# A change to a kernel

A Trainium2 kernel in raw Bass. Each change is traced through the code before it is run; then its result is given, and at the end why.

## The inputs

The reference program's inputs, by name, type and shape:

~~~text
L0_attn_x: float32 [8, 256, 256]
L0_attn_time_decay: float32 [256]
L0_attn_time_first: float32 [256]
L0_attn_time_mix_k: float32 [256]
L0_attn_time_mix_v: float32 [256]
L0_attn_time_mix_r: float32 [256]
L0_attn_Wk: float32 [256, 256]
L0_attn_Wv: float32 [256, 256]
L0_attn_Wr: float32 [256, 256]
L0_attn_Wo: float32 [256, 256]
L0_ffn_gate_w: float32 [8, 256]
L0_ffn_gate_proj: float32 [8, 176, 256]
L0_ffn_up_proj: float32 [8, 176, 256]
L0_ffn_down_proj: float32 [8, 256, 176]
L1_attn_q_w: float32 [256, 256]
L1_attn_q_b: float32 [256]
L1_attn_k_w: float32 [256, 256]
L1_attn_k_b: float32 [256]
L1_attn_v_w: float32 [256, 256]
L1_attn_v_b: float32 [256]
L1_attn_o_w: float32 [256, 256]
L1_attn_o_b: float32 [256]
L1_ffn_w1: float32 [704, 256]
L1_ffn_w2: float32 [704, 256]
L1_ffn_w3: float32 [256, 704]
~~~

## The kernel

This version passes the check below. Parts that the changes do not touch are left out, as marked.

~~~python
from contextlib import ExitStack
import concourse.bass as bass
from concourse import mybir
P = 128
F32 = mybir.dt.float32
F32R = mybir.dt.float32r
U32 = mybir.dt.uint32
ALU = mybir.AluOpType
ACT = mybir.ActivationFunctionType
AX_X = mybir.AxisListType.X
B, T, C = 8, 256, 256
KC = C // P
NT = T // P
E, F = 8, 176
FE = P // E
NCH = F // FE
HID = 704
NF = -(-HID // P)
HEAD = 16
NH = C // HEAD
HK = NH // KC
KVW = P + HK
VW = C + HK
LN_EPS = 1e-5
Z_EPS = 1e-6
GAMMA_EPS = 1e-8
LOW = -1e38
MIX, U_COL, TD_COL, QB_COL = 0, 3, 4, 5
NVEC = 6
WARM = (10, 9, 9, 10, 5, 5, 4, 5, 12, 5)
HDEPTH = 4
SDEPTH = 3
def rotating(c, depth, per_batch=NCH):
    if c >= depth:
        return depth
    back = [x for x in range(per_batch) if x % depth == c % depth][-1]
    return per_batch - back + c
def past(eng, sem, value):
    if isinstance(value, int) and value < 1:
        return
    eng.wait_ge(sem, value)
def build(nc, xT, x, vecs, rows, consts, mask, Wk, Wv, Wr, Wo, gate_w, w_gate, w_up, w_down,
          Wq3, Wk3, Wv3, Wo3, W1, W2, W3, out):
    ctx = ExitStack()
    with ctx:
        def sb(name, shape, dt=F32):
            return ctx.enter_context(nc.sbuf_tensor(name, shape, dt))
        def pb(name, shape):
            return ctx.enter_context(nc.psum_tensor(name, shape, F32))
        def sem(name):
            return ctx.enter_context(nc.semaphore(name))
# ... lines 52 to 57 left out
        gw_hi = sb("gw_hi", [P, KC, E], F32R)
        gw_lo = sb("gw_lo", [P, KC, E], F32R)
        gate_hi = sb("gate_hi", [P, KC, NCH * P], F32R)
        gate_lo = sb("gate_lo", [P, KC, NCH * P], F32R)
        up_hi = sb("up_hi", [P, KC, NCH * P], F32R)
        up_lo = sb("up_lo", [P, KC, NCH * P], F32R)
        down_hi = sb("down_hi", [P, NCH, C], F32R)
        down_lo = sb("down_lo", [P, NCH, C], F32R)
        w1q = sb("w1q", [P, KC, NF * P], F32R)
        w2q = sb("w2q", [P, KC, NF * P], F32R)
        w3q = sb("w3q", [P, NF, C], F32R)
        vec = sb("vec", [P, KC, NVEC])
        wdec = sb("wdec", [P, KC])
        qb1 = sb("qb1", [P, KC])
# ... lines 72 to 85 left out
        M = sb("M", [P, KC, 1 + T])
        AR = sb("AR", [P, 4, KC, T])
        V2 = sb("V2", [P, 2, KC, T])
        ND = sb("ND", [P, 2, KC, 1 + T])
        kS = ND[:, 0, :, 1:]
        y = V2[:, 1, :, :]
        x1 = sb("x1", [P, NT, C])
        x1k = sb("x1k", [P, NT, C])
        x1h = sb("x1h", [P, KC, T], F32R)
        x1l = sb("x1l", [P, KC, T], F32R)
        hb = sb("hb", [P, HDEPTH, T])
        hh = sb("hh", [P, SDEPTH, T], F32R)
        hl = sb("hl", [P, SDEPTH, T], F32R)
        TW = sb("TW", [P, T])
        twt = sb("twt", [P, NT, P])
        twb = sb("twb", [P, NT, P])
        lg = sb("lg", [P, NT, E])
        mx8 = sb("mx8", [P, NT, 8])
        ix8 = sb("ix8", [P, NT, 8], U32)
# ... lines 105 to 107 left out
        STAGE = KC * NCH * P
        arena = sb("arena", [P, 2 * STAGE])
        stage = [arena[:, i * STAGE:(i + 1) * STAGE] for i in range(2)]
        raw_kvr = stage[1][:, 0:3 * KC * C].rearrange("p (j k n) -> p j k n", j=3, k=KC)
        raw_att = stage[1][:, 0:4 * KC * C].rearrange("p (j k n) -> p j k n", j=4, k=KC)
        raw12 = stage[1][:, 0:2 * KC * HID].rearrange("p (j k n) -> p j k n", j=2, k=KC)
        raw3 = stage[0][:, 0:NF * C].rearrange("p (k c) -> p k c", k=NF)
        U = KC * T
        x2 = arena[:, 0:U].rearrange("p (t c) -> p t c", t=NT)
# ... lines 117 to 123 left out
        VX = 6 * U + 2 * C
        KV, FB = VX + NT * VW, VX + NT * VW + KC * KVW
# ... lines 126 to 140 left out
        G = pb("G", [P, 2, 2, T])
        D = pb("D", [P, NT, C])
        Tb = pb("Tb", [P, KC, T])
        Q = pb("Q", [P, 3, 2 * T])
        O = pb("O", [P, NT, C])
        in_vec, in_cst, in_msk, in_wo1, in_gw, in_xT, in_x = map(
            sem, ("in_vec", "in_cst", "in_msk", "in_wo1", "in_gw", "in_xT", "in_x"))
        in_kvr = [sem(f"in_w{j}") for j in "kvr"]
        kvr_hi_ok, k_lo_ok, vr_lo_ok, in_bias = map(sem, ("kvr_hi_ok", "k_lo_ok", "vr_lo_ok", "in_bias"))
        mixf_ok, mixh_ok, mixl_ok = map(sem, ("mixf_ok", "mixh_ok", "mixl_ok"))
        in_gate, in_up, in_down, in_w12, in_w3 = map(sem, ("in_gate", "in_up", "in_down", "in_w12", "in_w3"))
        in_att, out_x4, att_hi_ok, att_lo_ok = map(sem, ("in_att", "out_x4", "att_hi_ok", "att_lo_ok"))
        preset, decay_e, wdec_ok, pads_ok = map(sem, ("preset", "decay_e", "wdec_ok", "pads_ok"))
        gate_hi_ok, gate_lo_ok = sem("gate_hi_ok"), sem("gate_lo_ok")
        up_hi_ok, up_lo_ok = sem("up_hi_ok"), sem("up_lo_ok")
        down_hi_ok, down_lo_ok = sem("down_hi_ok"), sem("down_lo_ok")
        wsum_ok, gamma_ok, thr_ok, w12a_ok, w12q_ok, w3a_ok, w3q_ok = map(
            sem, ("wsum_ok", "gamma_ok", "thr_ok", "w12a_ok", "w12q_ok", "w3a_ok", "w3q_ok"))
        dx_ok, kp1_ok, vp1_ok, kvr_ok, kS_ok, vS_ok, ra_ok, M_ok = map(
            sem, ("dx_ok", "kp1_ok", "vp1_ok", "kvr_ok", "kS_ok", "vS_ok", "ra_ok", "M_ok"))
        lag_ok, ar_ok, exps_ok, ea_ok, nd_ok, t1_ok = map(
            sem, ("lag_ok", "ar_ok", "exps_ok", "ea_ok", "nd_ok", "t1_ok"))
        nd2_ok, qq_ok, ln_ok, arg_ok, sr_ok, y_ok, o1_ok = map(
            sem, ("nd2_ok", "qq_ok", "ln_ok", "arg_ok", "sr_ok", "y_ok", "o1_ok"))
        v2_ok = [sem("v2_next_ok"), sem("v2_out_ok")]
# ... lines 166 to 170 left out
        x_ok = [sem(f"x{i}_ok") for i in range(4)]
        x1k_ok, x1Tp_ok, x1h_ok, x1l_ok, gw_hi_ok, gw_lo_ok = map(
            sem, ("x1k_ok", "x1Tp_ok", "x1h_ok", "x1l_ok", "gw_hi_ok", "gw_lo_ok"))
        router_ok, lg_ok, mx_ok, ix_ok, gap_ok, tanh_ok, sel_ok, top_ok, twab_ok, twt_ok, twp_ok, tw_ok = map(
            sem, ("router_ok", "lg_ok", "mx_ok", "ix_ok", "gap_ok", "tanh_ok", "sel_ok", "top_ok", "twab_ok",
                  "twt_ok", "twp_ok", "tw_ok"))
        gu_ok, silu_ok, hu_ok, h_ok, hh_ok, hl_ok, down_ok = map(
            sem, ("gu_ok", "silu_ok", "hu_ok", "h_ok", "hh_ok", "hl_ok", "down_ok"))
        x2Tp_ok, x2h_ok, x2l_ok, x2b_ok, q_ok, k_ok, v_ok = map(
            sem, ("x2Tp_ok", "x2h_ok", "x2l_ok", "x2b_ok", "q_ok", "k_ok", "v_ok"))
        qt_ok, qe_ok, qp_ok, kt_ok, kc_ok, ke_ok, kp_ok, vx_ok = map(
            sem, ("qt_ok", "qe_ok", "qp_ok", "kt_ok", "kc_ok", "ke_ok", "kp_ok", "vx_ok"))
        kvp_ok, kvm_ok, at_ok, ze_ok, zr_ok, an_ok, anTp_ok, anh_ok, anl_ok, o3_ok = map(
            sem, ("kvp_ok", "kvm_ok", "at_ok", "ze_ok", "zr_ok", "an_ok", "anTp_ok", "anh_ok", "anl_ok", "o3_ok"))
        x3Tp_ok, x3h_ok, x3l_ok, f12_ok, th_ok, fx_ok, fh_ok, fl_ok, w3_ok = map(
            sem, ("x3Tp_ok", "x3h_ok", "x3l_ok", "f12_ok", "th_ok", "fx_ok", "fh_ok", "fl_ok", "w3_ok"))
        xT_v = xT.rearrange("(k p) (n t) -> n p k t", p=P, t=T)
        x_v = x.rearrange("n (t p) c -> n p t c", p=P)
        out_v = out.rearrange("n (t p) c -> n p t c", p=P)
        def batch_of(view, n):
            return view[bass.ds(n, 1)].rearrange("n p a b -> (n p) a b") if not isinstance(n, int) else view[n]
        def flat(w):
            return w[:, :, :].rearrange("p a b -> p (a b)")
        def chunked(w):
            return w.rearrange("(k p) d -> p k d", p=P)
        LOOP = (2, B - 2)
        def slots(eng, slot):
            for b in range(-2, LOOP[0]):
                slot(b, 0 <= b, 1 <= b, -1 <= b, True)
            with eng.Fori(*LOOP) as b:
                slot(b, True, True, True, True)
            for b in range(LOOP[1], B + 1):
                slot(b, b < B, True, b + 1 < B, b + 2 < B)
        def difference(eng):
            eng.tensor_tensor(dx[:, :, :], xs[:, :, 1:], xs[:, :, 0:T], ALU.subtract).then_inc(dx_ok, 1)
        mix_full = (M[:, :, 1:], M[:, :, 1:], dx[:, :, :])
        def mix_low(eng, j):
            eng.tensor_tensor(mix[:, 1, j % 2, :, :], mix_full[j], mix[:, 0, j % 2, :, :].bitcast(F32),
                              ALU.subtract).then_inc(mixl_ok, 1)
        def value_product(eng, i):
            eng.tensor_tensor(V2[:, i, :, :], AR[:, 1 + 2 * i, :, :], vS[:, :, :], ALU.mult).then_inc(v2_ok[i], 1)
        block = ctx.enter_context(nc.Block())
        @block.sync
        def _(sp):
# ... lines 215 to 218 left out
            sp.dma_start(cst[:, :, :], consts).then_inc(in_cst, 16)
            sp.dma_start(stage[0], w_gate).then_inc(in_gate, 16)
            def slot(b, experts, attn, rwkv, proj):
                if isinstance(b, int) and b == -2:
                    sp.wait_ge(kvr_hi_ok, 3)
                    sp.wait_ge(k_lo_ok, 1)
                    sp.wait_ge(vr_lo_ok, 2)
                    sp.dma_start(stage[1], w_up).then_inc(in_up, 16)
                    sp.wait_ge(mixf_ok, 3)
                    sp.dma_start(xs[:, :, 1:], xT_v[1]).then_inc(in_xT, 16)
# ... lines 229 to 236 left out
                        sp.wait_ge(x1Tp_ok, b + 1)
                    sp.dma_start(x1[:, :, :], batch_of(x_v, b + 1)).then_inc(in_x, 16)
                if isinstance(b, int) and b == -1:
                    sp.dma_start(gw[:, :, :], chunked(gate_w)).then_inc(in_gw, 16)
                    sp.wait_ge(gate_hi_ok, 1)
                    sp.wait_ge(gate_lo_ok, 1)
                    sp.dma_start(stage[0], w_down).then_inc(in_down, 16)
                    sp.dma_start(msk[:, :, :], mask).then_inc(in_msk, 16)
                    sp.dma_start(bias_o[:, :], rows[2:3, :].broadcast_to([P, C])).then_inc(in_msk, 16)
                    sp.wait_ge(up_hi_ok, 1)
                    sp.wait_ge(up_lo_ok, 1)
                    for j, w in enumerate((Wq3, Wk3, Wv3, Wo3)):
                        sp.dma_start(raw_att[:, j, :, :], chunked(w)).then_inc(in_att, 16)
                if isinstance(b, int) and b == 0:
                    sp.wait_ge(down_hi_ok, 1)
                    sp.wait_ge(down_lo_ok, 1)
                    full = HID // P
                    sp.dma_start(raw3[:, 0:full, :], chunked(W3[0:full * P, :])).then_inc(in_w3, 16)
                    sp.dma_start(raw3[0:HID - full * P, full, :], W3[full * P:HID, :]).then_inc(in_w3, 16)
                    sp.wait_ge(att_hi_ok, 1)
                    sp.wait_ge(att_lo_ok, 1)
                    for i, w in enumerate((W1, W2)):
                        sp.dma_start(raw12[:, i, :, :], chunked(w)).then_inc(in_w12, 16)
                    sp.wait_ge(w12q_ok, 2)
# ... lines 261 to 268 left out
        def _(pe):
            def f32_product(dst, pairs):
                for i, (l, r) in enumerate(pairs):
                    last = pe.matmul(dst, l, r, start=i == 0, stop=i == len(pairs) - 1)
                return last
            def transposes(src, dst):
                for t in range(NT):
                    for k in range(KC):
                        last = pe.transpose(dst[:, k, t * P:(t + 1) * P], src[:, t, k * P:(k + 1) * P], ident)
                return last
            def split_product(dst, pairs):
                return f32_product(dst, [p for (lh, ll), (rh, rl) in pairs for p in ((lh, rh), (lh, rl), (ll, rh))])
            def keep_clock(n):
                for _ in range(n):
                    pe.matmul(G[:, 0, 0, 0:P], ones[:, :], ones[:, :], start=True, stop=True)
            def gate_up(b, c):
                if c == 0:
                    pe.wait_ge(x1h_ok, b + 1)
                    pe.wait_ge(x1l_ok, b + 1)
                past(pe, hu_ok, NCH * b + c - 1)
                cols = slice(c * P, (c + 1) * P)
                for i, (wh, wl) in enumerate(((gate_hi, gate_lo), (up_hi, up_lo))):
                    last = f32_product(G[:, c % 2, i, :], [
                        (w[:, k, cols], xx[:, k, :]) for k in range(KC)
                        for w, xx in ((wh, x1h), (wh, x1l), (wl, x1h))])
                last.then_inc(gu_ok, 1)
            def down(b, c):
                pe.wait_ge(hl_ok, NCH * b + c + 1)
                if c == 0:
                    if isinstance(b, int) and b == 0:
                        pe.wait_ge(down_hi_ok, 1)
                        pe.wait_ge(down_lo_ok, 1)
                    past(pe, r_ok[1], b)
                s = c % SDEPTH
                for t in range(NT):
                    tok = slice(t * P, (t + 1) * P)
                    for i, (l, r) in enumerate(((hh, down_hi), (hh, down_lo), (hl, down_hi))):
                        last = pe.matmul(D[:, t, :], l[:, s, tok], r[:, c, :], start=c == 0 and t == 0 and i == 0,
                                         stop=c == NCH - 1 and i == 2, skip_group_check=True)
                last.then_inc(down_ok, 1)
            def router(b):
                for t in range(NT):
                    tok = slice(t * P, (t + 1) * P)
                    last = split_product(O[:, 0, t * E:(t + 1) * E],
                                         [((x1h[:, k, tok], x1l[:, k, tok]), (gw_hi[:, k, :], gw_lo[:, k, :]))
                                          for k in range(KC)])
                last.then_inc(router_ok, 1)
            def by_token(dst, j, t):
                tok = slice(t * P, (t + 1) * P)
                return split_product(dst, [((xh[:, k, tok], xl[:, k, tok]), (att_hi[:, j, k, :], att_lo[:, j, k, :]))
                                           for k in range(KC)])
            def project(b, j):
                pe.wait_ge(mixl_ok, 3 * (b + 2) + j + 1)
                if isinstance(b, int) and b in (-1, 0):
                    pe.wait_ge((kS_ok, vS_ok, ra_ok)[j], b + 2)
                if isinstance(b, int) and b == -2:
                    pe.wait_ge(*((k_lo_ok, 1) if j == 0 else (vr_lo_ok, j)))
                for d in range(KC):
                    cols = slice(d * P, (d + 1) * P)
                    last = split_product(Q[:, j, d * T:(d + 1) * T],
                                         [((kvr_hi[:, j, k, cols], kvr_lo[:, j, k, cols]),
                                           (mix[:, 0, j % 2, k, :], mix[:, 1, j % 2, k, :])) for k in range(KC)])
                last.then_inc((kp1_ok, vp1_ok, kvr_ok)[j], 1)
# ... lines 332 to 362 left out
            def slot(b, experts, attn, rwkv, proj):
                first = isinstance(b, int) and b == 0
                after_output = isinstance(b, int) and b == -1
                if not experts and attn:
                    pe.wait_ge(hu_ok, NCH * B)
                    keep_clock(WARM[3])
                if experts:
# ... lines 370 to 467 left out
                if first:
                    pe.wait_ge(wsum_ok, 3)
                    pe.wait_ge(lg_ok, 1)
                    pe.matmul(O[:, 0, 0:3], ones[:, :], wsum[:, :], start=True, stop=True).then_inc(gamma_ok, 1)
                if rwkv:
                    if not (experts or attn):
# ... lines 474 to 542 left out
        @block.scalar
        def _(act):
            def copy(dst, src):
                return act.activation(dst, src, ACT.Copy)
            def silu(b, c):
                act.wait_ge(gu_ok, NCH * b + c + 1)
                past(act, hl_ok, NCH * b + c + 1 - rotating(c, HDEPTH))
                act.activation(hb[:, c % HDEPTH, :], G[:, c % 2, 0, :], ACT.Silu).then_inc(silu_ok, 1)
            def h_high(b, c):
                act.wait_ge(h_ok, NCH * b + c + 1)
                past(act, down_ok, NCH * b + c + 1 - rotating(c, SDEPTH))
                copy(hh[:, c % SDEPTH, :], hb[:, c % HDEPTH, :]).then_inc(hh_ok, 1)
            def keys(b, rwkv):
                act.wait_ge(kp1_ok, b + 3)
                if rwkv:
                    act.wait_ge(t1_ok, b + 2)
                copy(kS, Q[:, 0, :].rearrange("p (k t) -> p k t", k=KC)).then_inc(kS_ok, 1)
            def mix_high(b, j):
                n = 3 * (b + 2) + j + 1
                act.wait_ge(mixf_ok, n)
                if j == 2:
                    act.wait_ge(kp1_ok, b + 3)
                copy(mix[:, 0, j % 2, :, :], mix_full[j]).then_inc(mixh_ok, 1)
            def values(b):
                act.wait_ge(vp1_ok, b + 3)
                past(act, v2_ok[0], b + 2)
                past(act, v2_ok[1], b + 2)
                copy(vS[:, :, :], Q[:, 1, :].rearrange("p (k t) -> p k t", k=KC)).then_inc(vS_ok, 1)
            def gates(b):
                act.wait_ge(kvr_ok, b + 3)
                r = Q[:, 2, :].rearrange("p (k t) -> p k t", k=KC)
                act.activation(ra[:, :, :], r, ACT.Abs)
                act.activation(rn[:, :, :], r, ACT.Relu, scale=-1.0).then_inc(ra_ok, 1)
            def exponentials(b):
                act.wait_ge(ar_ok, b + 2)
                act.activation(AR[:, :, :, :], AR[:, :, :, :], ACT.Exp).then_inc(exps_ok, 1)
            def gate_exponential(b):
                act.wait_ge(ra_ok, b + 2)
                act.activation(ra[:, :, :], ra[:, :, :], ACT.Exp, scale=-1.0).then_inc(ea_ok, 1)
            def tanh_half(b, f):
                act.wait_ge(f12_ok, NF * (b - 1) + f + 1)
                past(act, fl_ok, NF * (b - 1) + f + 1 - SDEPTH)
                act.activation(fb[:, f % SDEPTH, :], Q[:, f % 3, 0:T], ACT.Tanh, scale=0.5).then_inc(th_ok, 1)
            def f_high(b, f):
                act.wait_ge(fx_ok, NF * (b - 1) + f + 1)
                past(act, w3_ok, NF * (b - 1) + f + 1 - SDEPTH)
                copy(fh[:, f % SDEPTH, :], fb[:, f % SDEPTH, :]).then_inc(fh_ok, 1)
            def slot(b, experts, attn, rwkv, proj):
                first = isinstance(b, int) and b == 0
                if experts:
                    act.wait_ge(x_ok[0], b + 1)
                    past(act, r_ok[1], b)
                    copy(x1k[:, :, :], x1[:, :, :]).then_inc(x1k_ok, 1)
                    silu(b, 0)
                    silu(b, 1)
                if attn:
                    act.wait_ge(x2Tp_ok, b)
                    copy(xh[:, :, :], Tb[:, :, :]).then_inc(x2h_ok, 1)
                if experts:
                    act.wait_ge(gap_ok, b + 1)
# ... lines 603 to 609 left out
                if isinstance(b, int) and b == -1:
                    act.wait_ge(in_up, 16)
                    copy(flat(up_hi), stage[1]).then_inc(up_hi_ok, 1)
                    gates(b - 1)
                    gate_exponential(b)
# ... lines 615 to 617 left out
                if experts:
                    act.wait_ge(twp_ok, b + 1)
                    copy(TW[:, :], Tb[:, 0, :]).then_inc(tw_ok, 1)
                if rwkv and not (isinstance(b, int) and b < 1):
                    gate_exponential(b)
                if attn:
                    act.wait_ge(qt_ok, b)
                    act.activation(qS, qS, ACT.Exp).then_inc(qe_ok, 1)
                if experts:
                    h_high(b, 0)
                    h_high(b, 1)
                    silu(b, 3)
                if first:
                    silu(b, 4)
                    h_high(b, 2)
                    exponentials(b)
                    values(b - 1)
                    gates(b - 1)
                    gate_exponential(b)
                if proj and not (isinstance(b, int) and b < 1):
                    mix_high(b, 0)
                if experts:
                    if not first:
                        silu(b, 4)
                        h_high(b, 2)
                    h_high(b, 3)
                if attn:
                    act.wait_ge(anTp_ok, b)
                    copy(xh[:, :, :], Tb[:, :, :]).then_inc(anh_ok, 1)
                if proj and not (isinstance(b, int) and b < 0):
                    mix_high(b, 1)
                if experts:
                    silu(b, 5)
                    h_high(b, 4)
                if rwkv:
                    act.preload_act_table_set("natural_log_exp_and_others")
                    act.wait_ge(qq_ok, b + 2)
                    act.activation(AR[:, 2, :, :], AR[:, 2, :, :], ACT.Ln).then_inc(ln_ok, 1)
                if proj and not (isinstance(b, int) and b < 0):
                    mix_high(b, 2)
                if rwkv:
                    act.wait_ge(arg_ok, b + 2)
                    act.activation(AR[:, 3, :, :], AR[:, 3, :, :], ACT.Exp, scale=-1.0).then_inc(sr_ok, 1)
                if experts:
                    silu(b, 6)
                    h_high(b, 5)
                if proj and not (isinstance(b, int) and b == -1):
                    keys(b, rwkv)
                    if not (isinstance(b, int) and b < 0):
                        values(b)
                if isinstance(b, int) and b == -2:
                    act.wait_ge(in_gate, 16)
                    copy(flat(gate_hi), stage[0]).then_inc(gate_hi_ok, 1)
                if isinstance(b, int) and b == -1:
                    act.wait_ge(in_down, 16)
                    copy(flat(down_hi), stage[0]).then_inc(down_hi_ok, 1)
                if experts:
                    silu(b, 7)
                    h_high(b, 6)
                if proj and not (isinstance(b, int) and b < 0):
                    gates(b)
                if experts:
                    silu(b, 8)
                    h_high(b, 7)
                if attn:
                    act.wait_ge(x3Tp_ok, b)
                    copy(xh[:, :, :], Tb[:, :, :]).then_inc(x3h_ok, 1)
                if experts:
                    silu(b, 9)
                    h_high(b, 8)
                if attn:
                    tanh_half(b, 0)
                    tanh_half(b, 1)
                    f_high(b, 0)
                if experts:
                    silu(b, 10)
                    h_high(b, 9)
                if attn:
                    f_high(b, 1)
                    tanh_half(b, 2)
                if rwkv:
                    act.wait_ge(x1Tp_ok, b + 2)
                    copy(x1h[:, :, :], Tb[:, :, :]).then_inc(x1h_ok, 1)
                if isinstance(b, int) and b == -1:
                    keys(b, True)
                    act.wait_ge(in_att, 64)
                    copy(att_hi[:, :, :, :], raw_att).then_inc(att_hi_ok, 1)
                if attn:
                    f_high(b, 2)
                    tanh_half(b, 3)
                if experts:
                    h_high(b, 10)
                if attn:
                    f_high(b, 3)
                    tanh_half(b, 4)
                    f_high(b, 4)
                    tanh_half(b, 5)
                    f_high(b, 5)
            act.wait_ge(in_vec, 16)
            act.activation(wdec[:, :], vec[:, :, TD_COL], ACT.Exp).then_inc(decay_e, 1)
            for j in range(3):
                act.wait_ge(in_kvr[j], 16)
                copy(kvr_hi[:, j, :, :], raw_kvr[:, j, :, :]).then_inc(kvr_hi_ok, 1)
            slots(act, slot)
        @block.vector
        def _(dve):
            def add_residual(i, psum, res, dst, value):
                dve.tensor_tensor(dst, psum, res, ALU.add).then_inc(r_ok[i], 1)
                dve.wait_ge(r_ok[i], value)
                for t in range(NT):
                    last = dve.bn_stats(st[:, i, t, :], dst[:, t, :])
                last.then_inc(st_ok[i], 1)
                dve.wait_ge(preset, 4)
                dve.wait_ge(st_ok[i], value)
                for t in range(NT):
                    last = dve.bn_aggr(mv[:, i, t, :], st[:, i, t, :])
                last.then_inc(mv_ok[i], 1)
            def normalise(i, src, dst, value):
                dve.wait_ge(rs_ok[i], value)
                dve.wait_ge(mv_ok[i], value)
                for t in range(NT):
                    last = dve.tensor_scalar(dst[:, t, :], src[:, t, :], mv[:, i, t, 0:1], rs[:, i, t:t + 1],
                                             ALU.subtract, ALU.mult)
                last.then_inc(x_ok[i], 1)
            def low_transposed(hi_ok, lo_ok, value):
                dve.wait_ge(hi_ok, value)
                dve.tensor_tensor(xl[:, :, :], Tb[:, :, :], xh[:, :, :].bitcast(F32), ALU.subtract).then_inc(lo_ok, 1)
            def maxima(b):
                dve.wait_ge(mixl_ok, 3 * (b + 2) + 2)
                dve.wait_ge(kS_ok, b + 3)
                for k in range(KC):
                    last = dve.tensor_tensor_scan(M[:, k, 1:], wdec[:, k:k + 1].broadcast_to([P, T]), kS[:, k, :],
                                                  LOW, ALU.add, ALU.max)
                last.then_inc(M_ok, 1)
# ... lines 752 to 804 left out
            def gate_times_up(b, c):
                dve.wait_ge(silu_ok, NCH * b + c + 1)
                h = hb[:, c % HDEPTH, :]
                dve.tensor_tensor(h, h, G[:, c % 2, 1, :], ALU.mult).then_inc(hu_ok, 1)
            def ternary_gate(b, f):
                dve.wait_ge(th_ok, NF * (b - 1) + f + 1)
                h = fb[:, f % SDEPTH, :]
                dve.scalar_tensor_tensor(h, h, 1.0, Q[:, f % 3, T:2 * T], ALU.add, ALU.mult).then_inc(fx_ok, 1)
            def low_part(raw, hi, lo):
                return dve.tensor_tensor(lo, raw, hi.bitcast(F32), ALU.subtract)
            def quantise_sum(j):
                if j == 2:
                    dve.wait_ge(down_lo_ok, 1)
                    dve.memset(stage[0][HID % P:, (NF - 1) * C:NF * C], 0.0).then_inc(pads_ok, 1)
                    dve.wait_ge(in_w3, 32)
                    dve.wait_ge(pads_ok, 1)
                else:
                    dve.wait_ge(in_w12, 32)
                dve.tensor_reduce(wsum[:, j:j + 1], raw3 if j == 2 else raw12[:, j, :, :], mybir.AxisListType.XY,
                                  ALU.add, apply_absolute_value=True).then_inc(wsum_ok, 1)
            flat_ar = AR[:, :, :, :].rearrange("p a b c -> p (a b c)")
            def quantise_thresholds():
                dve.wait_ge(gamma_ok, 1)
                for i, s in enumerate((0.5, -0.5)):
                    last = dve.tensor_scalar(thr[:, i, :], O[:, 0, 0:3], s / (C * HID), s * GAMMA_EPS, ALU.mult,
                                             ALU.add)
                last.then_inc(thr_ok, 1)
                dve.wait_ge(thr_ok, 1)
            def quantise(j, step):
                tmp = flat_ar[:, 0:KC * HID].rearrange("p (k n) -> p k n", k=KC)
                w = (w1q, w2q)[j]
                if step == 0:
                    if j:
                        dve.wait_ge(w12q_ok, 1)
                    dve.tensor_scalar(tmp, raw12[:, j, :, :], thr[:, 1, j:j + 1], None, ALU.is_lt).then_inc(w12a_ok, 1)
                else:
                    dve.wait_ge(w12a_ok, j + 1)
                    dve.scalar_tensor_tensor(w[:, :, 0:HID], raw12[:, j, :, :], thr[:, 0, j:j + 1], tmp,
                                             ALU.is_gt, ALU.subtract).then_inc(w12q_ok, 1)
            def quantise_out(step):
                below = flat_ar[:, 0:NF * C].rearrange("p (k c) -> p k c", k=NF)
                if step == 0:
                    dve.wait_ge(w12q_ok, 2)
                    dve.tensor_scalar(below, raw3, thr[:, 1, 2:3], 0.5, ALU.is_lt, ALU.mult).then_inc(w3a_ok, 1)
                elif step == 1:
                    dve.wait_ge(w3a_ok, 1)
                    dve.tensor_scalar(raw3, raw3, thr[:, 0, 2:3], 0.5, ALU.is_gt, ALU.mult).then_inc(w3a_ok, 1)
                else:
                    dve.wait_ge(w3a_ok, 2)
                    dve.tensor_tensor(w3q[:, :, :], raw3, below, ALU.subtract).then_inc(w3q_ok, 1)
                    dve.wait_ge(w3q_ok, 1)
            def slot(b, experts, attn, rwkv, proj):
# ... lines 857 to 860 left out
                if attn and not (isinstance(b, int) and b == 1):
                    normalise(3, x4, x4, b - 1)
                if experts:
                    gate_times_up(b, 1)
                if attn:
                    low_transposed(x2h_ok, x2l_ok, b)
                if experts:
                    dve.wait_ge(router_ok, b + 1)
                    dve.tensor_copy(lg[:, :, :], O[:, 0, 0:NT * E].rearrange("p (t e) -> p t e", t=NT))\
                       .then_inc(lg_ok, 1)
                    dve.wait_ge(preset, 4)
                    dve.wait_ge(lg_ok, b + 1)
                    for t in range(NT):
                        last = dve.max(mx8[:, t, :], lg[:, t, :])
                    last.then_inc(mx_ok, 1)
                    dve.wait_ge(mx_ok, b + 1)
                    past(dve, top_ok, b)
                    dve.tensor_tensor(gap[:, :], mx8[:, :, 1], mx8[:, :, 0], ALU.subtract).then_inc(gap_ok, 1)
                    for t in range(NT):
                        last = dve.max_index(ix8[:, t, :], mx8[:, t, :], lg[:, t, :])
# ... lines 881 to 885 left out
                    dve.wait_ge(tanh_ok, b + 1)
                    for i, s in enumerate((-0.5, 0.5)):
                        last = dve.tensor_scalar(top[:, i, :], gap[:, :], s, 0.5, ALU.mult, ALU.add)
                    last.then_inc(top_ok, 1)
# ... lines 890 to 934 left out
                if first:
                    gate_times_up(b, 4)
                    dve.wait_ge(att_hi_ok, 1)
                    low_part(raw_att, att_hi[:, :, :, :], att_lo[:, :, :, :]).then_inc(att_lo_ok, 1)
                    quantise_sum(2)
                if attn:
# ... lines 941 to 1057 left out
                if isinstance(b, int) and b == -1:
                    dve.wait_ge(in_gw, 16)
                    dve.tensor_copy(gw_hi[:, :, :], gw[:, :, :]).then_inc(gw_hi_ok, 1)
                    dve.wait_ge(gw_hi_ok, 1)
                    low_part(gw[:, :, :], gw_hi[:, :, :], gw_lo[:, :, :]).then_inc(gw_lo_ok, 1)
                    mixed(b, 1)
                    mixed(b, 2)
# ... lines 1065 to 1075 left out
                if experts:
                    dve.wait_ge(down_ok, NCH * (b + 1))
                    dve.wait_ge(x1k_ok, b + 1)
                    if attn:
# ... lines 1080 to 1111 left out
            dve.wait_ge(kvr_hi_ok, 1)
            low_part(raw_kvr[:, 0, :, :], kvr_hi[:, 0, :, :], kvr_lo[:, 0, :, :]).then_inc(k_lo_ok, 1)
            slots(dve, slot)
        @block.gpsimd
        def _(pool):
            def deviation(i, value):
                pool.wait_ge(mv_ok[i], value)
                pool.tensor_tensor(ve[:, i, :], mv[:, i, :, 1], eps[:, :], ALU.add).then_inc(ve_ok[i], 1)
                pool.wait_ge(ve_ok[i], value)
                pool.tensor_tensor(rs[:, i, :], ve[:, i, :], neghalf[:, :], ALU.pow).then_inc(rs_ok[i], 1)
            def low_part(hi_ok, raw, hi, lo, lo_ok):
                pool.wait_ge(hi_ok, 1)
                pool.tensor_tensor(flat(lo), raw, flat(hi).bitcast(F32), ALU.subtract).then_inc(lo_ok, 1)
            def next_mix_low(b, j):
                pool.wait_ge(mixh_ok, 3 * (b + 2) + j + 1)
                mix_low(pool, j)
            def next_values(b):
                pool.wait_ge(exps_ok, b + 2)
                pool.wait_ge(vS_ok, b + 2)
                pool.wait_ge(o1_ok, b + 1)
                value_product(pool, 0)
            def next_difference(b):
                pool.wait_ge(in_xT, 16 * (b + 3))
                pool.wait_ge(mixl_ok, 3 * (b + 2))
                difference(pool)
            def weigh(b, c):
                pool.wait_ge(hu_ok, NCH * b + c + 1)
                if c == 0:
                    pool.wait_ge(tw_ok, b + 1)
                h = hb[:, c % HDEPTH, :]
                pool.tensor_tensor(h, h, TW[:, :], ALU.mult).then_inc(h_ok, 1)
            def h_low(b, c):
                pool.wait_ge(hh_ok, NCH * b + c + 1)
                pool.tensor_tensor(hl[:, c % SDEPTH, :], hb[:, c % HDEPTH, :], hh[:, c % SDEPTH, :].bitcast(F32),
                                   ALU.subtract).then_inc(hl_ok, 1)
            def f_low(b, f):
                pool.wait_ge(fh_ok, NF * (b - 1) + f + 1)
                pool.tensor_tensor(fl[:, f % SDEPTH, :], fb[:, f % SDEPTH, :], fh[:, f % SDEPTH, :].bitcast(F32),
                                   ALU.subtract).then_inc(fl_ok, 1)
            def slot(b, experts, attn, rwkv, proj):
                if attn:
                    pool.wait_ge(x2Tp_ok, b)
                    pool.tensor_tensor(x2, x2, bias_o[:, :].unsqueeze(1).broadcast_to([P, NT, C]), ALU.add)\
                        .then_inc(x2b_ok, 1)
                if proj and not (isinstance(b, int) and b < 0):
# ... lines 1157 to 1159 left out
                if isinstance(b, int) and b == -1:
                    low_part(gate_hi_ok, stage[0], gate_hi, gate_lo, gate_lo_ok)
                    next_difference(b)
                    low_part(up_hi_ok, stage[1], up_hi, up_lo, up_lo_ok)
                if experts:
                    weigh(b, 0)
                    weigh(b, 1)
                    h_low(b, 0)
                if experts:
                    weigh(b, 2)
                    h_low(b, 1)
                if proj and not (isinstance(b, int) and b < 1):
                    next_mix_low(b, 0)
                if experts:
                    weigh(b, 3)
                    h_low(b, 2)
                if isinstance(b, int) and b == 0:
                    next_values(b)
                if rwkv and not (isinstance(b, int) and b == -1):
                    value_product(pool, 1)
                if proj and not (isinstance(b, int) and b < 0):
                    next_mix_low(b, 1)
                if experts:
                    weigh(b, 4)
                    h_low(b, 3)
                    weigh(b, 5)
                    h_low(b, 4)
                if proj and not (isinstance(b, int) and b < 0):
                    next_mix_low(b, 2)
                if experts:
                    weigh(b, 6)
                if attn:
                    deviation(2, b)
                if experts:
                    h_low(b, 5)
                    weigh(b, 7)
                if rwkv:
                    deviation(0, b + 2)
                if isinstance(b, int) and b == -1:
                    low_part(down_hi_ok, stage[0], down_hi, down_lo, down_lo_ok)
                if experts:
                    h_low(b, 6)
                    weigh(b, 8)
                    h_low(b, 7)
                    weigh(b, 9)
                if attn:
                    f_low(b, 0)
                if experts:
                    h_low(b, 8)
                    weigh(b, 10)
                if attn:
                    f_low(b, 1)
                    f_low(b, 2)
                if experts:
                    h_low(b, 9)
                if attn:
                    f_low(b, 3)
                if experts:
                    h_low(b, 10)
                if attn:
                    f_low(b, 4)
                    f_low(b, 5)
                if experts:
                    deviation(1, b + 1)
                if attn:
                    deviation(3, b)
            for j in (1, 2):
                pool.wait_ge(kvr_hi_ok, j + 1)
                pool.tensor_tensor(kvr_lo[:, j, :, :], raw_kvr[:, j, :, :], kvr_hi[:, j, :, :].bitcast(F32),
                                   ALU.subtract).then_inc(vr_lo_ok, 1)
            pool.wait_ge(preset, 4)
            slots(pool, slot)
def kernel(**inputs):
    import numpy as np
# ... lines 1234 to 1237 left out
    def turned(w):
        return np.ascontiguousarray(w.T)
    def by_channel(w):
        t = w.reshape(E, NCH, FE, KC, P).transpose(4, 3, 1, 0, 2)
        return np.ascontiguousarray(t).reshape(P, KC * NCH * P)
# ... lines 1243 to 1270 left out
    args = [nc.dram_tensor(f"in_{k}", v.shape, mybir.dt.from_np(v.dtype), kind="ExternalInput").ap()
            for k, v in arrays.items()]
    out = nc.dram_tensor("out_0", (B, T, C), F32, kind="ExternalOutput").ap()
# ... lines 1274 to 1277 left out
~~~

## The check

Each version is built for the chip and then run in the instruction-level simulator with its race detector on. The run must end, and the outputs must be finite and agree with the reference within bounds. A version can fail by a data race, a semaphore race, a deadlock, NaN or inf, wrong values, a read of memory that it has not written, or a refusal by the build. The simulator fills memory that was never written with NaN and refuses most reads of bytes that still belong to an earlier tile.

## Change 1, to the kernel above

~~~diff
--- before.py
+++ after.py
@@ -61,8 +61,7 @@
         gate_lo = sb("gate_lo", [P, KC, NCH * P], F32R)
         up_hi = sb("up_hi", [P, KC, NCH * P], F32R)
         up_lo = sb("up_lo", [P, KC, NCH * P], F32R)
-        down_hi = sb("down_hi", [P, NCH, C], F32R)
-        down_lo = sb("down_lo", [P, NCH, C], F32R)
+        down_w = sb("down_w", [P, NCH, C])
         w1q = sb("w1q", [P, KC, NF * P], F32R)
         w2q = sb("w2q", [P, KC, NF * P], F32R)
         w3q = sb("w3q", [P, NF, C], F32R)
@@ -94,8 +93,6 @@
         x1h = sb("x1h", [P, KC, T], F32R)
         x1l = sb("x1l", [P, KC, T], F32R)
         hb = sb("hb", [P, HDEPTH, T])
-        hh = sb("hh", [P, SDEPTH, T], F32R)
-        hl = sb("hl", [P, SDEPTH, T], F32R)
         TW = sb("TW", [P, T])
         twt = sb("twt", [P, NT, P])
         twb = sb("twb", [P, NT, P])
@@ -153,7 +150,6 @@
         preset, decay_e, wdec_ok, pads_ok = map(sem, ("preset", "decay_e", "wdec_ok", "pads_ok"))
         gate_hi_ok, gate_lo_ok = sem("gate_hi_ok"), sem("gate_lo_ok")
         up_hi_ok, up_lo_ok = sem("up_hi_ok"), sem("up_lo_ok")
-        down_hi_ok, down_lo_ok = sem("down_hi_ok"), sem("down_lo_ok")
         wsum_ok, gamma_ok, thr_ok, w12a_ok, w12q_ok, w3a_ok, w3q_ok = map(
             sem, ("wsum_ok", "gamma_ok", "thr_ok", "w12a_ok", "w12q_ok", "w3a_ok", "w3q_ok"))
         dx_ok, kp1_ok, vp1_ok, kvr_ok, kS_ok, vS_ok, ra_ok, M_ok = map(
@@ -174,8 +170,7 @@
         router_ok, lg_ok, mx_ok, ix_ok, gap_ok, tanh_ok, sel_ok, top_ok, twab_ok, twt_ok, twp_ok, tw_ok = map(
             sem, ("router_ok", "lg_ok", "mx_ok", "ix_ok", "gap_ok", "tanh_ok", "sel_ok", "top_ok", "twab_ok",
                   "twt_ok", "twp_ok", "tw_ok"))
-        gu_ok, silu_ok, hu_ok, h_ok, hh_ok, hl_ok, down_ok = map(
-            sem, ("gu_ok", "silu_ok", "hu_ok", "h_ok", "hh_ok", "hl_ok", "down_ok"))
+        gu_ok, silu_ok, hu_ok, h_ok, down_ok = map(sem, ("gu_ok", "silu_ok", "hu_ok", "h_ok", "down_ok"))
         x2Tp_ok, x2h_ok, x2l_ok, x2b_ok, q_ok, k_ok, v_ok = map(
             sem, ("x2Tp_ok", "x2h_ok", "x2l_ok", "x2b_ok", "q_ok", "k_ok", "v_ok"))
         qt_ok, qe_ok, qp_ok, kt_ok, kc_ok, ke_ok, kp_ok, vx_ok = map(
@@ -240,7 +235,7 @@
                     sp.dma_start(gw[:, :, :], chunked(gate_w)).then_inc(in_gw, 16)
                     sp.wait_ge(gate_hi_ok, 1)
                     sp.wait_ge(gate_lo_ok, 1)
-                    sp.dma_start(stage[0], w_down).then_inc(in_down, 16)
+                    sp.dma_start(flat(down_w), w_down).then_inc(in_down, 16)
                     sp.dma_start(msk[:, :, :], mask).then_inc(in_msk, 16)
                     sp.dma_start(bias_o[:, :], rows[2:3, :].broadcast_to([P, C])).then_inc(in_msk, 16)
                     sp.wait_ge(up_hi_ok, 1)
@@ -248,8 +243,7 @@
                     for j, w in enumerate((Wq3, Wk3, Wv3, Wo3)):
                         sp.dma_start(raw_att[:, j, :, :], chunked(w)).then_inc(in_att, 16)
                 if isinstance(b, int) and b == 0:
-                    sp.wait_ge(down_hi_ok, 1)
-                    sp.wait_ge(down_lo_ok, 1)
+                    sp.wait_ge(pads_ok, 1)
                     full = HID // P
                     sp.dma_start(raw3[:, 0:full, :], chunked(W3[0:full * P, :])).then_inc(in_w3, 16)
                     sp.dma_start(raw3[0:HID - full * P, full, :], W3[full * P:HID, :]).then_inc(in_w3, 16)
@@ -293,18 +287,16 @@
                         for w, xx in ((wh, x1h), (wh, x1l), (wl, x1h))])
                 last.then_inc(gu_ok, 1)
             def down(b, c):
-                pe.wait_ge(hl_ok, NCH * b + c + 1)
+                pe.wait_ge(h_ok, NCH * b + c + 1)
                 if c == 0:
                     if isinstance(b, int) and b == 0:
-                        pe.wait_ge(down_hi_ok, 1)
-                        pe.wait_ge(down_lo_ok, 1)
+                        pe.wait_ge(in_down, 16)
                     past(pe, r_ok[1], b)
-                s = c % SDEPTH
+                s = c % HDEPTH
                 for t in range(NT):
                     tok = slice(t * P, (t + 1) * P)
-                    for i, (l, r) in enumerate(((hh, down_hi), (hh, down_lo), (hl, down_hi))):
-                        last = pe.matmul(D[:, t, :], l[:, s, tok], r[:, c, :], start=c == 0 and t == 0 and i == 0,
-                                         stop=c == NCH - 1 and i == 2, skip_group_check=True)
+                    last = pe.matmul(D[:, t, :], hb[:, s, tok], down_w[:, c, :], start=c == 0 and t == 0,
+                                     stop=c == NCH - 1, skip_group_check=True)
                 last.then_inc(down_ok, 1)
             def router(b):
                 for t in range(NT):
@@ -546,12 +538,8 @@
                 return act.activation(dst, src, ACT.Copy)
             def silu(b, c):
                 act.wait_ge(gu_ok, NCH * b + c + 1)
-                past(act, hl_ok, NCH * b + c + 1 - rotating(c, HDEPTH))
+                past(act, down_ok, NCH * b + c + 1 - rotating(c, HDEPTH))
                 act.activation(hb[:, c % HDEPTH, :], G[:, c % 2, 0, :], ACT.Silu).then_inc(silu_ok, 1)
-            def h_high(b, c):
-                act.wait_ge(h_ok, NCH * b + c + 1)
-                past(act, down_ok, NCH * b + c + 1 - rotating(c, SDEPTH))
-                copy(hh[:, c % SDEPTH, :], hb[:, c % HDEPTH, :]).then_inc(hh_ok, 1)
             def keys(b, rwkv):
                 act.wait_ge(kp1_ok, b + 3)
                 if rwkv:
@@ -624,12 +612,9 @@
                     act.wait_ge(qt_ok, b)
                     act.activation(qS, qS, ACT.Exp).then_inc(qe_ok, 1)
                 if experts:
-                    h_high(b, 0)
-                    h_high(b, 1)
                     silu(b, 3)
                 if first:
                     silu(b, 4)
-                    h_high(b, 2)
                     exponentials(b)
                     values(b - 1)
                     gates(b - 1)
@@ -639,8 +624,6 @@
                 if experts:
                     if not first:
                         silu(b, 4)
-                        h_high(b, 2)
-                    h_high(b, 3)
                 if attn:
                     act.wait_ge(anTp_ok, b)
                     copy(xh[:, :, :], Tb[:, :, :]).then_inc(anh_ok, 1)
@@ -648,7 +631,6 @@
                     mix_high(b, 1)
                 if experts:
                     silu(b, 5)
-                    h_high(b, 4)
                 if rwkv:
                     act.preload_act_table_set("natural_log_exp_and_others")
                     act.wait_ge(qq_ok, b + 2)
@@ -660,7 +642,6 @@
                     act.activation(AR[:, 3, :, :], AR[:, 3, :, :], ACT.Exp, scale=-1.0).then_inc(sr_ok, 1)
                 if experts:
                     silu(b, 6)
-                    h_high(b, 5)
                 if proj and not (isinstance(b, int) and b == -1):
                     keys(b, rwkv)
                     if not (isinstance(b, int) and b < 0):
@@ -668,30 +649,23 @@
                 if isinstance(b, int) and b == -2:
                     act.wait_ge(in_gate, 16)
                     copy(flat(gate_hi), stage[0]).then_inc(gate_hi_ok, 1)
-                if isinstance(b, int) and b == -1:
-                    act.wait_ge(in_down, 16)
-                    copy(flat(down_hi), stage[0]).then_inc(down_hi_ok, 1)
                 if experts:
                     silu(b, 7)
-                    h_high(b, 6)
                 if proj and not (isinstance(b, int) and b < 0):
                     gates(b)
                 if experts:
                     silu(b, 8)
-                    h_high(b, 7)
                 if attn:
                     act.wait_ge(x3Tp_ok, b)
                     copy(xh[:, :, :], Tb[:, :, :]).then_inc(x3h_ok, 1)
                 if experts:
                     silu(b, 9)
-                    h_high(b, 8)
                 if attn:
                     tanh_half(b, 0)
                     tanh_half(b, 1)
                     f_high(b, 0)
                 if experts:
                     silu(b, 10)
-                    h_high(b, 9)
                 if attn:
                     f_high(b, 1)
                     tanh_half(b, 2)
@@ -705,8 +679,6 @@
                 if attn:
                     f_high(b, 2)
                     tanh_half(b, 3)
-                if experts:
-                    h_high(b, 10)
                 if attn:
                     f_high(b, 3)
                     tanh_half(b, 4)
@@ -814,7 +786,7 @@
                 return dve.tensor_tensor(lo, raw, hi.bitcast(F32), ALU.subtract)
             def quantise_sum(j):
                 if j == 2:
-                    dve.wait_ge(down_lo_ok, 1)
+                    dve.wait_ge(gate_lo_ok, 1)
                     dve.memset(stage[0][HID % P:, (NF - 1) * C:NF * C], 0.0).then_inc(pads_ok, 1)
                     dve.wait_ge(in_w3, 32)
                     dve.wait_ge(pads_ok, 1)
@@ -864,7 +836,6 @@
                     gate_times_up(b, 1)
                 if attn:
                     low_transposed(x2h_ok, x2l_ok, b)
-                if experts:
                     dve.wait_ge(router_ok, b + 1)
                     dve.tensor_copy(lg[:, :, :], O[:, 0, 0:NT * E].rearrange("p (t e) -> p t e", t=NT))\
                        .then_inc(lg_ok, 1)
@@ -1140,10 +1111,6 @@
                     pool.wait_ge(tw_ok, b + 1)
                 h = hb[:, c % HDEPTH, :]
                 pool.tensor_tensor(h, h, TW[:, :], ALU.mult).then_inc(h_ok, 1)
-            def h_low(b, c):
-                pool.wait_ge(hh_ok, NCH * b + c + 1)
-                pool.tensor_tensor(hl[:, c % SDEPTH, :], hb[:, c % HDEPTH, :], hh[:, c % SDEPTH, :].bitcast(F32),
-                                   ALU.subtract).then_inc(hl_ok, 1)
             def f_low(b, f):
                 pool.wait_ge(fh_ok, NF * (b - 1) + f + 1)
                 pool.tensor_tensor(fl[:, f % SDEPTH, :], fb[:, f % SDEPTH, :], fh[:, f % SDEPTH, :].bitcast(F32),
@@ -1164,15 +1131,12 @@
                 if experts:
                     weigh(b, 0)
                     weigh(b, 1)
-                    h_low(b, 0)
                 if experts:
                     weigh(b, 2)
-                    h_low(b, 1)
                 if proj and not (isinstance(b, int) and b < 1):
                     next_mix_low(b, 0)
                 if experts:
                     weigh(b, 3)
-                    h_low(b, 2)
                 if isinstance(b, int) and b == 0:
                     next_values(b)
                 if rwkv and not (isinstance(b, int) and b == -1):
@@ -1181,9 +1145,7 @@
                     next_mix_low(b, 1)
                 if experts:
                     weigh(b, 4)
-                    h_low(b, 3)
                     weigh(b, 5)
-                    h_low(b, 4)
                 if proj and not (isinstance(b, int) and b < 0):
                     next_mix_low(b, 2)
                 if experts:
@@ -1191,31 +1153,21 @@
                 if attn:
                     deviation(2, b)
                 if experts:
-                    h_low(b, 5)
                     weigh(b, 7)
                 if rwkv:
                     deviation(0, b + 2)
-                if isinstance(b, int) and b == -1:
-                    low_part(down_hi_ok, stage[0], down_hi, down_lo, down_lo_ok)
-                if experts:
-                    h_low(b, 6)
+                if experts:
                     weigh(b, 8)
-                    h_low(b, 7)
                     weigh(b, 9)
                 if attn:
                     f_low(b, 0)
                 if experts:
-                    h_low(b, 8)
                     weigh(b, 10)
                 if attn:
                     f_low(b, 1)
                     f_low(b, 2)
-                if experts:
-                    h_low(b, 9)
                 if attn:
                     f_low(b, 3)
-                if experts:
-                    h_low(b, 10)
                 if attn:
                     f_low(b, 4)
                     f_low(b, 5)
~~~

### Trace

1. The hunks in order.
- Buffers: `down_hi`, `down_lo`, `hh` and `hl` go; `down_w` [P, NCH, C] in F32 arrives.
- Semaphores `down_hi_ok`, `down_lo_ok`, `hh_ok`, `hl_ok` go.
- SP: `w_down` is loaded into `flat(down_w)` instead of `stage[0]`; at b = 0 the W3 load waits `pads_ok` 1.
- PE `down`: waits `h_ok` and `in_down`, and runs one fp32 matmul per t from `hb[:, s, tok]` and `down_w[:, c, :]` into `D`, s = c % HDEPTH.
- ACT: `silu` waits `down_ok` for its `hb` slot; every `h_high` and the `down_hi` copy go.
- DVE: `quantise_sum(2)` waits `gate_lo_ok`; in `slot`, one line `if experts:` before `dve.wait_ge(router_ok, b + 1)` goes.
- Pool: every `h_low` and the `down` low part go; one `if experts:` is merged.

2. Load of `down_w`. `flat(down_w)` has NCH * C = 22... check: FE = 128 // 8 = 16 and NCH = 176 // 16 = 11, so 11 * 256 = 2816 elements. `stage[0]` holds KC * NCH * P = 2 * 11 * 128 = 2816. The shapes agree. Source and destination are both F32 as printed (`arena` uses the default dtype), so the SP queue does no cast. The only reader is `down`; at b = 0, c = 0 it waits `in_down` 16, the full count of the one DMA. This closes.

3. SBUF room. Two [11, 256] arrays and two [3, 256] arrays are replaced by one [11, 256], so space falls. No sum is needed.

4. The fp32 matmul. Is the new operand pair legal? `hb` and `down_w` are both fp32 in SBUF, and `D[:, t, :]` is 256 fp32 in PSUM, within one bank. For both t together `D` is 512 fp32, one 2 KiB bank. `start` is set only for c = 0, t = 0. The Trainium skill states that `first_mm` clears the bits of the whole bank on the written quadrants, so t = 1 at c = 0 finds its bits clear and overwrites; c = 1 to 10 accumulate. That keeps the accumulation right.

5. Rotation of `hb`. Slot c % 4 is rewritten by `silu(b, c)`. At c = 4, `rotating(4, 4)` is 4, so the wait is `down_ok >= 11b + 1`, which is the completion of `down(b, 0)`, the last reader of slot 0. At c = 0, back = 8, rotating = 11 - 8 + 0 = 3, so the wait is 11b - 2, which is `down(b - 1, 8)`: the previous user of slot 0. At c = 10 the wait is 11b + 7, `down(b, 6)`, slot 2. The slots are covered. Whether PE's issue order of `down` and `gate_up` lets ACT pass `silu(0, 4)` lies in lines 370 to 467, which are left out.

6. W3 into `stage[0]`. DVE waits `gate_lo_ok` 1, clears the pad, increments `pads_ok`, then waits `in_w3` 32. SP waits `pads_ok` 1 before the two W3 DMAs. Is there a cycle? DVE's clear needs only `gate_lo_ok`, raised by Pool at b = -1 after reading `stage[0]`; Pool had waited `gate_hi_ok`, so ACT's read is finished too. The order is clear, then load, with no loop. DVE's earlier wait on `att_hi_ok` is met by ACT at the end of its slot -1, from DMAs that SP issues at b = -1.

7. DVE's `slot`. With the line removed the text reads
`if attn:` / `low_transposed(x2h_ok, x2l_ok, b)` / `dve.wait_ge(router_ok, b + 1)` / copy to `lg` `.then_inc(lg_ok, 1)` and onward.
The indentation is the same, so the router block now belongs to `if attn:`. Does any slot have `experts` without `attn`? `slots` passes `slot(b, 0 <= b, 1 <= b, -1 <= b, True)` for b = -2, -1, 0, 1. At b = 0: experts True, attn False. So the block is skipped at b = 0: `lg_ok`, `mx_ok` and `gap_ok` stay at 0. The last slot, b = 8, has experts False and attn True: there it would run and wait `router_ok >= 9`, while `router` belongs to experts and would give at most 8 over b = 0 to 7, if issued once per batch.

8. Who needs those increments at b = 0? ACT: under `if experts:`, `act.wait_ge(gap_ok, b + 1)`, so `gap_ok >= 1`. The only printed increment of `gap_ok` is in the skipped DVE block. PE: under `if first:`, `pe.wait_ge(lg_ok, 1)`, whose only printed increment is also there. Both wait at batch 0.

9. Can DVE reach b = 1 and release them? Lines 881 to 885 are left out, so whether the wait on `tanh_ok` sits in the same block is not visible; both cases are taken. If it is reached at b = 0, `tanh_ok >= 1` needs ACT, which is stuck at `gap_ok`. If it is skipped too, DVE at b = 0 goes on to `gate_times_up(b, 4)`, which waits `silu_ok >= 5`. ACT's `silu(b, 4)` comes after its `gap_ok` wait in the queue, and the `silu` calls printed before that wait are only 0 and 1. So DVE stops inside b = 0 either way, and cannot reach the slot that would raise `gap_ok`.

10. Pool at b = 0: `weigh(b, 0)` waits `tw_ok` 1, which ACT raises after the `gap_ok` wait. Pool stops as well. SP's remaining waits do not feed `gap_ok`.

11. Does something fail earlier? Slots -2 and -1 have experts and attn False, so the router block is skipped there before and after the change. The removed names (`hh_ok`, `hl_ok`, `down_hi_ok`, `down_lo_ok`) have no printed use remaining. The `silu`/`down` rotation in step 5 orders its writes and reads, and no printed instruction of slots -2 and -1 touches unwritten bytes through the new code.

12. Weighing. The down projection, its slot reuse and the W3 staging hold on the printed lines. The lost `if experts:` leaves ACT waiting on `gap_ok >= 1` and PE on `lg_ok >= 1` at batch 0 while DVE waits on ACT; this occurs on every schedule and precedes any output. The mismatch at b = 8 is never reached. The forecast is a deadlock.

Verdict before the run: it deadlocks (chance of passing: 2 in 100).

### Result

The version deadlocked.

~~~text
DeadlockException: Deadlock detected!
simulate(): machine quiescent with 49 timeline(s) still parked — deadlock:
  core 0 I-2431: parked on SemWait { wait: SyncWait { sync_type: semaphore, id: 198, ant_name: Some("gap_ok"), wait_mode: sem_ge_imm, wait_value: Some(1), wait_reg: None }, receive_overhead_ns: 8 }
  core 0 I-3154: parked on SemWait { wait: SyncWait { sync_type: semaphore, id: 207, ant_name: Some("silu_ok"), wait_mode: sem_ge_imm, wait_value: Some(4), wait_reg: None }, receive_overhead_ns: 7 }
  core 0 I-339: parked on SemWait { wait: SyncWait { sync_type: semaphore, id: 203, ant_name: Some("twt_ok"), wait_mode: sem_ge_imm, wait_value: Some(1), wait_reg: None }, receive_overhead_ns: 29 }
[cut]
~~~

## Trying a fix

Steps 7 to 9 found it: ACT is parked on `gap_ok` 1, and DVE likely on `silu_ok` 4, the value of `gate_times_up(0, 3)`, one chunk before the one step 9 names. The repair must return the router block to `experts`; the message is cut.

~~~diff
--- before.py
+++ after.py
@@ -837,4 +837,5 @@
                 if attn:
                     low_transposed(x2h_ok, x2l_ok, b)
+                if experts:
                     dve.wait_ge(router_ok, b + 1)
                     dve.tensor_copy(lg[:, :, :], O[:, 0, 0:NT * E].rearrange("p (t e) -> p t e", t=NT))\
~~~

With the guard back, DVE raises `lg_ok` and `gap_ok` at batch 0 and skips the block at b = 8, so ACT, PE and Pool go on. The remaining risk is the new `down_ok` wait in `silu(b, 4)` and later: it needs `down(b, 0)` early enough in PE's left-out order, which the first deadlock may have hidden. The `pads_ok` handshake has no cycle on the printed lines. A pass is the likelier outcome. Chance of passing: 86 in 100.

The patched version passed the check.

The run confirms that the router block belongs to `experts`, and no other fault stops the version in the simulator; the patched version was not run on a chip. The patch cures the fault and gives up no part of the change. PE's left-out order did not block the new `down_ok` waits, though the pass alone does not show by what margin. `gate_times_up(0, 3)` is a guess at left-out lines, marked likely.

## Why change 1 failed

The deciding rule comes from the code: a wait cannot end when the increment it needs is skipped and every later one stands behind that same wait. Here DVE skips `gap_ok` at b = 0, and to reach b = 1, where it would raise it, DVE needs `silu` calls that ACT issues only after its `gap_ok` wait. Before the change, `if experts:` put the router block's increments under the same flag as ACT's wait for them, so both ran at b = 0 and neither at b = 8. A chip would hang too (not run); the Trainium skill, Debugging Trainium Hangs, lists unsatisfiable semaphore waits as a cause.

The trace in hindsight. The forecast of the trace was right. Step 7, the `gap_ok` half of step 8 and the conclusion of step 9 that DVE stops inside b = 0 decided it.

Step 1 is false in "one `if experts:` is merged": on Pool the two that held only `h_low(b, 9)` and `h_low(b, 10)` go, and the one over `weigh(b, 8)` stays.

Step 6 is false in "DVE's clear needs only `gate_lo_ok`": under `if first:` the queue first passes `gate_times_up(b, 4)`, waiting `silu_ok` 5, and `att_hi_ok` 1, which the step adds afterwards.

Step 9 allowed for left-out lines, but its "goes on to `gate_times_up(b, 4)`" leaves out an earlier stop, likely `gate_times_up(0, 3)`.

Steps 8 and 12 are false in holding PE at `lg_ok` 1: under `if first:` PE must first pass `wsum_ok` 3, which needs `quantise_sum(2)`, and as printed that call stands behind `gate_times_up(b, 4)` on DVE. PE stops before its `lg_ok` wait.

Step 5 left PE's issue order open; the run of the patched version settles that no deadlock arises there in simulation. The b = 8 fault of step 7 is absent from the patched version.

To carry over. When a change deletes lines near Python conditionals, check which `if` each remaining line now belongs to, and run the first and last slots where the flags differ, matching every wait with an increment that still runs.
